# A change to a kernel

A Trainium2 kernel in raw Bass. Each change is traced through the code before it is run; then its result is given, and at the end why.

## The inputs

From the reference program:

~~~python
kernel_name = 'mk_macaron_d1_jaxref_r8_a7a9cc'
~~~

The reference program's inputs, by name, type and shape:

~~~text
L0_attn_x: float32 [8, 512, 128]
L0_attn_w_qkv: float32 [192, 128]
L0_attn_w_proj: float32 [128, 128]
L0_attn_q_gain: float32 [16]
L0_ffn_router_w: float32 [8, 128]
L0_ffn_rg: float32 [8, 128, 512]
L0_ffn_ru: float32 [8, 128, 512]
L0_ffn_rd: float32 [8, 512, 128]
L0_ffn_sg: float32 [128, 1024]
L0_ffn_su: float32 [128, 1024]
L0_ffn_sd: float32 [1024, 128]
~~~

## The kernel

This version passes the check below. Parts that the changes do not touch are left out, as marked.

~~~python
from contextlib import ExitStack
import numpy as np
import concourse.bass as bass
from concourse import mybir
F32 = mybir.dt.float32
F32R = mybir.dt.float32r
BF16 = mybir.dt.bfloat16
U32 = mybir.dt.uint32
ALU = mybir.AluOpType
ACT = mybir.ActivationFunctionType
AX = mybir.AxisListType.X
P = 128
BATCH, SEQ, DIM = 8, 512, 128
TILES = BATCH * SEQ // P
TPB = SEQ // P
CHUNKS = TILES // TPB
NE, TOPK = 8, 2
CAP = int(1.25 * BATCH * SEQ / NE)
ST = CAP // P
HALF = CAP // 2
SLOTS = NE * CAP
IR, IS = 4 * DIM, 8 * DIM
RT, SHT = IR // P, IS // P
NH, NKV, HD = 16, 4, 8
REP = NH // NKV
QKV = (NH + 2 * NKV) * HD
# ... lines 27 to 32 left out
SEG = SHT
assert SEG == 2 * RT
SU = CHUNKS * SEG
UNITS = SU + NE * SEG
AHEAD = 3
SPLITS = 4
# ... lines 39 to 49 stand in the diff
    c[:, C_ID:C_ID + P] = np.eye(P)
    c[:, C_BEFORE:C_BEFORE + P] = i[:, None] < i[None, :]
    c[:, C_MASK_KQ:C_MASK_KQ + P] = np.where(i[None, :] >= i[:, None], 0.0, MASKED)
# ... lines 53 to 56 left out
    sin = np.sin(ang).astype(np.float32).reshape(TPB, P, HD // 2).transpose(1, 0, 2)
    c[:, C_COS:C_COS + 32] = np.concatenate([cos, cos], -1).reshape(P, 32)
    c[:, C_SIN:C_SIN + 32] = np.concatenate([sin, -sin], -1).reshape(P, 32)
# ... lines 60 to 66 stand in the diff
    return c
def late(i, than):
    return not isinstance(i, int) or i >= than
class Steps:
    def __init__(self, eng, sem, start=0):
        self.eng, self.sem, self.at, self.k = eng, sem, start, 0
    def done(self, instruction):
        self.k += 1
        return instruction.then_inc(self.sem, 1)
    def wait(self):
        self.eng.wait_ge(self.sem, self.at + self.k)
    def link(self, instruction):
        self.done(instruction)
        self.wait()
    def enter(self, i, per):
        self.first, self.per = self.at + self.k, per
# ... lines 83 to 86 left out
def bcast(ap, n):
    return ap.unsqueeze(len(ap.shape)).broadcast_to(list(ap.shape) + [n])
def bcast_at(ap, axis, n):
    shape = list(ap.shape)
    return ap.unsqueeze(axis).broadcast_to(shape[:axis] + [n] + shape[axis:])
def build(nc, x_in, consts, w_qkv, w_proj, gain, router_t, rg, ru, rd, sg, su, sd, out):
    with ExitStack() as ctx:
        def sb(name, shape, dt=F32, stack=ctx):
            return stack.enter_context(nc.sbuf_tensor(name, shape, dt))
        def sem(name):
            return ctx.enter_context(nc.semaphore(name))
        xn_dram = nc.dram_tensor("xn_rows", [TILES * P, ROW], F32, kind="Internal").ap()
        y_dram = [nc.dram_tensor(f"y_rows_{f}", [TILES * P + SLOTS, DIM], F32, kind="Internal").ap() for f in range(2)]
        ps = ctx.enter_context(nc.psum_tensor("ps", [P, 8, 512], F32))
        x = sb("x", [P, TILES, DIM])
        cst = sb("cst", [P, C_END])
# ... lines 103 to 108 left out
        gain20 = sb("gain20", [P, NH + NKV])
        wqkv_t = sb("wqkv_t", [P, QKV])
        wproj_t = sb("wproj_t", [P, DIM])
        sg_s = [sb(f"sg_{p}", [P, IS], F32R) for p in ("hi", "lo")]
# ... lines 113 to 131 stand in the diff
        dve_at = [0]
        def refine(mine, dve, y, v, t):
            mine.link(dve.tensor_tensor(t, y, y, ALU.mult))
            mine.link(dve.tensor_tensor(t, t, v, ALU.mult))
            mine.link(dve.tensor_scalar(t, t, -0.5, 1.5, ALU.mult, ALU.add))
            return dve.tensor_tensor(y, y, t, ALU.mult)
# ... lines 138 to 147 left out
        def ffn(f):
            with ExitStack() as tmp:
                t_ = lambda n, sh, dt=F32: sb(f"{n}_{f}", sh, dt, tmp)
                xn = t_("xn", [P, XR, TPB, DIM])
                xt = [t_("xt_hi", [P, TILES * P], F32R), t_("xt_lo", [P, TILES * P], F32R)]
                s_ = t_("silu", [P, 2, 512])
# ... lines 154 to 168 stand in the diff
                by_e = lambda ap: ap.rearrange("p (t e) -> p t e", e=NE)
                by_ke = lambda ap: ap.rearrange("p (k t e) -> p k t e", k=TOPK, e=NE)
# ... lines 171 to 185 stand in the diff
                    by_w = lambda ap: ap.rearrange("p (a d) -> p a d", d=DIM)
                    tern["wneg"], tern["wabs"] = by_w(second[:, 0:384]), by_w(second[:, 384:768])
                    tern["wb"], tern["wdf"] = by_w(second[:, 768:960].bitcast(BF16)), by_w(second[:, 960:1152].bitcast(BF16))
                PD, LG, PT = 4, 5, 6
                wide = ps[:, PT:PT + 2, :].rearrange("p b c -> p (b c)")[:, 0:CAP]
                parts = ((0, 0), (0, 1), (1, 0))
# ... lines 192 to 207 stand in the diff
                    def _(sp):
                        rg_v = rg.rearrange("e h i -> h e i")
                        ru_v = ru.rearrange("e h i -> h e i")
                        rd_v = rd.rearrange("e (t p) d -> p e t d", p=P)
                        xn_v = xn_dram.rearrange("(t p) r -> p t r", p=P)
# ... lines 213 to 219 stand in the diff
                                sp.wait_ge(S["w_low_d"], (NE - 2) * f + e - 3)
                            sp.dma_start(wraw[u][:, 0, :], rg_v[:, e, :]).then_inc(s_wraw[u], 16)
                            sp.dma_start(wraw[u][:, 1, :], ru_v[:, e, :]).then_inc(s_wraw[u], 16)
                            sp.dma_start(wraw[u][:, 2, :].rearrange("p (t d) -> p t d", d=DIM), rd_v[:, e]).then_inc(s_wraw[u], 16)
                        def store_y(c):
                            sp.wait_ge(S["x_added"], C0 + c + 1)
                            sp.dma_start(y_v[:, TPB * c:TPB * (c + 1), :], x[:, TPB * c:TPB * (c + 1), :]).then_inc(S["y_stored"], 16)
                        if f == 0:
                            x_v = x_in.rearrange("(t p) d -> p t d", p=P)
# ... lines 229 to 240 stand in the diff
                        store_y(0)
                        sp.wait_ge(S["weighted"], f + 1)
# ... lines 243 to 248 stand in the diff
                            weights(e)
# ... lines 250 to 257 stand in the diff
                                sp.dma_start(out[i * rows:(i + 1) * rows, :].rearrange("(p r) d -> p (r d)", p=P),
                                             y_dram[f][i * rows:(i + 1) * rows, :].rearrange("(p r) d -> p (r d)", p=P))\
                                    .then_inc(S["out_stored"], 16)
                            sp.wait_ge(S["out_stored"], 64)
                    @block.gpsimd
                    def _(pool):
# ... lines 264 to 305 stand in the diff
                                pool.wait_ge(S["xn_stored"], 16 * CHUNKS * (f + 1))
                                pool.wait_ge(S["wd_stored"], 16 * (f + 1))
                            pool.wait_ge(S["gu_made"], U0 + PACE + j)
                            pool.indirect_dma_start(
                                out=xg[:, j, :], out_offset=None, in_=xn_dram,
# ... lines 311 to 319 stand in the diff
                                pool.wait_ge(S["y_stored"], 16 * CHUNKS * (f + 1))
                                pool.wait_ge(S["lists_kept"], f + 1)
                            else:
                                pool.wait_ge(S["added"], 16 * (f * NJ + ST * e))
                            for s in range(ST):
                                if e < NE - 1:
                                    pool.wait_ge(S["gu_made"], U0 + min(UNITS, SU + SEG * (e + 1) + AHEAD + s + 2))
                                j = ST * e + s
                                pool.indirect_dma_start(
                                    out=y_dram[f], out_offset=bass.IndirectOffsetOnAxis(sidx[:, j:j + 1], 0),
# ... lines 330 to 361 stand in the diff
                        def exponential():
                            act.wait_ge(S["exp_in"], f + 1)
                            act.activation(pr, lg, ACT.Exp).then_inc(S["exp_out"], 1)
                        def silu(n):
                            act.wait_ge(S["gu_made"], U0 + n + 1)
# ... lines 367 to 374 left out
                        def keep(s, half=0):
                            last = SEG * s + (SEG if s < CHUNKS else RT * (half + 1))
                            act.wait_ge(S["down_done"], U0 + last)
                            if half == 0 and s >= 2:
                                before = s - 2
# ... lines 380 to 383 left out
                        def high_rows(e):
# ... lines 385 to 387 left out
                            act.copy(xgt[e % 2][0], wide).then_inc(S["xg_hi"], 1)
                        def high_weights(e, part):
                            act.wait_ge(s_wraw[e % 2], 48 * (f * (NE // 2) + e // 2 + 1))
                            act.wait_ge(S["gu_made" if part == 0 else "down_done"], U0 + SU + SEG * (e - 1))
                            rows = slice(0, 2) if part == 0 else slice(2, 3)
                            act.copy(ws[e % 2][0][:, rows, :], wraw[e % 2][:, rows, :])\
# ... lines 394 to 407 stand in the diff
                            if n % SEG == 6 and n > SU:
                                keep(n // SEG, 0)
                            if n % SEG == 5 and SU - SEG < n < UNITS - SEG:
# ... lines 411 to 419 left out
                    def _(dve):
                        mine = Steps(dve, S["dve_steps"], dve_at[0])
                        if f == 0:
                            for t in range(TILES):
                                if t % (TILES // 4) == 0:
                                    dve.wait_ge(s_x[t // (TILES // 4)], 16)
                                last = dve.bn_stats(st[:, t, :], x[:, t, :])
# ... lines 427 to 436 stand in the diff
                            last.then_inc(S["xn_dve"], 1)
                        def low_x(c):
# ... lines 439 to 445 stand in the diff
                                                           in1=stat[:, 6, :], op0=ALU.mult, op1=ALU.mult))
# ... lines 447 to 453 stand in the diff
                            dve.tensor_copy(mask_qk[:], cst[:, C_MASK_QK:C_MASK_QK + P]).then_inc(S["consts_b"], 1)
                        ekey = bcast_at(cst[:, C_EKEY:C_EKEY + NE], 1, TILES)
                        pos = by_e(ps[:, LG, 256:512])
# ... lines 457 to 459 left out
                            mine.link(dve.tensor_tensor(key, key, ekey, ALU.mult))
                        def pick(k):
# ... lines 462 to 470 stand in the diff
                                mine.link(dve.tensor_reduce(sm[:, 3, :], lg, AX, ALU.max))
                                dve.tensor_tensor(lg, lg, bcast(sm[:, 3, :], NE), ALU.subtract).then_inc(S["exp_in"], 1)
                            elif n == 10:
# ... lines 474 to 497 left out
                            elif n == 17:
# ... lines 499 to 517 stand in the diff
                                mine.link(dve.scalar_tensor_tensor(out=lists[:, 0, :], in0=lists[:, 1, :], scalar=float(P),
                                                                   in1=lists[:, 0, :], op0=ALU.mult, op1=ALU.add))
                                dve.tensor_scalar(gidx[:], lists[:, 0, :], -float(P), 0.0, ALU.add, ALU.max).then_inc(S["listed"], 1)
# ... lines 521 to 524 left out
                        def ternary(i):
# ... lines 526 to 549 left out
                            elif i == 10:
# ... lines 551 to 565 stand in the diff
                                xc = x[:, TPB * s:TPB * (s + 1), :]
                                dve.scalar_tensor_tensor(out=xc, in0=ps[:, PT, :].rearrange("p (t d) -> p t d", d=DIM), scalar=0.5,
                                                         in1=xc, op0=ALU.mult, op1=ALU.add).then_inc(S["x_added"], 1)
                            else:
                                e = s - CHUNKS
                                dve.wait_ge(S["eo_turned"], E0 + e + 1)
                                if e >= 2:
                                    dve.wait_ge(S["added"], 16 * (f * NJ + ST * (e - 1)))
                                dve.tensor_tensor(eon[e % 2], wide.rearrange("p (s d) -> p s d", d=DIM),
                                                  bcast(xg[:, ST * e:ST * (e + 1), DIM + e], DIM), ALU.mult).then_inc(S["eo_made"], 1)
                        def low_rows(e):
# ... lines 577 to 606 stand in the diff
                    @block.tensor
                    def _(pe):
# ... lines 609 to 615 stand in the diff
                                mm = pe.transpose(ps[:, PT + c % 2, j * P:(j + 1) * P], xn[:, c % XR, j, :], ident)
                            mm.then_inc(S["xt_turned"], 1)
                        def logits(c):
                            pe.wait_ge(S["xt_lo"], C0 + c + 1)
                            if f == 0 and c == 0:
                                pe.wait_ge(S["shared_low"], 1)
                            for t in range(TPB * c, TPB * (c + 1)):
                                for j, (a, b) in enumerate(parts):
                                    mm = pe.matmul(ps[:, LG, t * NE:(t + 1) * NE], xt[b][:, t * P:(t + 1) * P], rw_s[a][:],
                                                   start=(j == 0), stop=(j == len(parts) - 1))
                            mm.then_inc(S["lg_made"], 1)
                        def counts():
# ... lines 628 to 632 left out
                            for t in range(TILES - 1):
                                rest = TILES - 1 - t
                                mm = pe.matmul(by_e(ps[:, LG, 256:512])[:, t + 1:, :], ones_b[:], bcast_at(msk[:, t, :], 1, rest),
                                               start=False, stop=(t == TILES - 2))
# ... lines 637 to 646 stand in the diff
                        def gate_up(n):
                            e, k = divmod(n - SU, SEG)
                            if n >= SU:
                                half, t = divmod(k, RT)
                                weights = [[w[:, j, t * P:(t + 1) * P] for w in ws[e % 2]] for j in range(2)]
# ... lines 652 to 658 left out
                            else:
                                c, k = divmod(n, SEG)
                                weights = [[w[:, k * P:(k + 1) * P] for w in ww] for ww in (sg_s, su_s)]
# ... lines 662 to 666 left out
                            for bank, w in enumerate(weights):
                                for j, (a, b) in enumerate(parts):
                                    mm = pe.matmul(ps[:, 2 * (n % 2) + bank, 0:width(n)], w[a], rhs[b], start=(j == 0),
                                                   stop=(j == len(parts) - 1))
                            mm.then_inc(S["gu_made"], 1)
                        def down(n):
                            e, k = divmod(n - SU, SEG)
                            if n >= SU:
# ... lines 675 to 680 left out
                                elif t == 0 and half == 0:
                                    pe.wait_ge(S["kept"], K0 + CHUNKS)
                                n_t = RT
                            else:
                                half, (c, t), n_t = 0, divmod(n, SEG), SEG
# ... lines 686 to 691 stand in the diff
                            for j, (a, b) in enumerate(parts):
                                mm = pe.matmul(ps[:, PD + half, 0:width(n)], w[a], hs[b][:, n % SPLITS, 0:width(n)],
                                               start=(t == 0 and j == 0), stop=(t == n_t - 1 and j == len(parts) - 1))
                            mm.then_inc(S["down_done"], 1)
                        def turn_result(s):
# ... lines 697 to 705 left out
                            for j in range((4 if s < CHUNKS else ST)):
                                mm = pe.transpose(wide[:, j * P:(j + 1) * P], dt_[s % 2][:, j * P:(j + 1) * P], ident)
                            mm.then_inc(S["dt_turned" if s < CHUNKS else "eo_turned"], 1)
                        def turn_rows(e):
# ... lines 710 to 719 left out
                            for j in range(ST):
                                mm = pe.transpose(wide[:, j * P:(j + 1) * P], xg[:, ST * e + j, 0:DIM], ident)
# ... lines 722 to 747 left out
        def attention():
# ... lines 749 to 755 left out
            with ExitStack() as tmp:
                t_ = lambda n, sh, dt=F32: sb(f"a_{n}", sh, dt, tmp)
                HK = NH + NKV
# ... lines 759 to 785 left out
                BO, BM, BX = 4, 5, 6
# ... lines 787 to 836 left out
                NEG_AT = 17
# ... lines 838 to 899 left out
                        def norm(b, p):
                            if late(b, EARLY):
                                pool.wait_ge(A["ms_made"], b + 1)
                                mine.link(pool.tensor_tensor(ms[:, 2, :], ms[:, 1, :], neg_half[:, 0:TPB * HK], ALU.pow))
                                pool.tensor_tensor(rs[:], ms[:, 2, :].rearrange("p (t h) -> p t h", h=HK),
                                                   bcast_at(gain20[:], 1, TPB), ALU.mult).then_inc(A["rs_made"], 1)
# ... lines 906 to 978 left out
                        def norm(b, p):
                            if not late(b, EARLY):
                                act.wait_ge(A["ms_made"], b + 1)
                                act.activation(ms[:, 2, :], ms[:, 0, :], ACT.Sqrt).then_inc(A["roots_made"], 1)
# ... lines 983 to 1014 left out
                        def norm(b, p):
                            if not late(b, EARLY):
                                dve.wait_ge(A["roots_made"], b + 1)
                                mine.link(refine(mine, dve, ms[:, 2, :], ms[:, 1, :], ms[:, 0, :]))
                                dve.tensor_tensor(rs[:], ms[:, 2, :].rearrange("p (t h) -> p t h", h=HK),
                                                  bcast_at(gain20[:], 1, TPB), ALU.mult).then_inc(A["rs_made"], 1)
# ... lines 1021 to 1214 left out
~~~

## The check

Each version is built for the chip and then run in the instruction-level simulator with its race detector on. The run must end, and the outputs must be finite and agree with the reference within bounds. A version can fail by a data race, a semaphore race, a deadlock, NaN or inf, wrong values, a read of memory that it has not written, or a refusal by the build. The simulator fills memory that was never written with NaN and refuses most reads of bytes that still belong to an earlier tile. The race detector takes semaphore waits and drains, with what follows from them, as order. Queue order serves between TensorE's matmuls and transposes, except in the row-tile case below; on another engine it does not order a compute instruction's write after an earlier compute instruction's read, whatever the distance. It also counts as data races, when nothing orders them, two engines on one PSUM bank and 32-partition quadrant, reads included; two matmuls from different row tiles of one tiling mode into one bank and quadrant; and two Pool instructions in which different Q7 cores both read or both write the same 16 partitions, the cores being counted from each operand's start partition. A wait on an engine's compute instruction covers its earlier compute instructions. Most reads of SBUF or PSUM bytes last written under another tensor's name are refused, padding included.

## Change 1, to the kernel above

~~~diff
--- before.py
+++ after.py
@@ -39,11 +39,12 @@
 NJ = NE * ST
 ROW = DIM + NE
 XR = 3
-LIST = 31
-PACE = LIST + 2
+WHOLE = range(SEG, 3 * SEG)
+LIST = 25
+PACE = LIST + 3
 C_ID, C_BEFORE, C_MASK_KQ, C_MASK_QK, C_COS, C_SIN, C_EKEY, C_EOFF = 0, 128, 256, 384, 512, 544, 576, 584
-C_COL, C_J, C_T1, C_PART, C_SPARE = 592, 720, 760, 792, 793
-C_END = 833
+C_COL, C_T1, C_PART, C_SPARE = 592, 720, 752, 753
+C_END = 793
 def constants():
     c = np.zeros((P, C_END), np.float32)
     i = np.arange(P)
@@ -60,7 +61,6 @@
     c[:, C_EKEY:C_EKEY + NE] = NE - np.arange(NE)
     c[:, C_EOFF:C_EOFF + NE] = CAP * np.arange(NE)
     c[:, C_COL:C_COL + P] = np.arange(P)
-    c[:, C_J:C_J + NJ] = P * np.arange(NJ)
     c[:, C_T1:C_T1 + TILES] = 1 + np.arange(TILES)
     c[:, C_PART] = i
     c[:, C_SPARE:C_SPARE + NJ] = TILES * P + P + P * np.arange(NJ)[None, :] + i[:, None]
@@ -113,19 +113,22 @@
         su_s = [sb(f"su_{p}", [P, IS], F32R) for p in ("hi", "lo")]
         sd_s = [sb(f"sd_{p}", [P, SHT, DIM], F32R) for p in ("hi", "lo")]
         rw_s = [sb(f"rw_{p}", [P, NE], F32R) for p in ("hi", "lo")]
+        sd_f = sb("sd_f", [P, SHT, DIM])
         neg_half = sb("neg_half", [P, TPB * (NH + NKV)])
+        tile_b = sb("tile_b", [P, TILES], BF16)
         st = sb("st", [P, TILES, 6])
         stat = sb("stat", [P, 8, TILES])
         mean, rstd, rms2 = stat[:, 0, :], stat[:, 1, :], stat[:, 2, :]
         S = {n: sem(n) for n in (
-            "stats_made", "root_made", "rstd_made", "xn_dve", "xn_pool", "xt_turned", "xt_hi", "xt_lo", "lg_made",
+            "stats_made", "root_made", "rstd_made", "xn_dve", "xn_act", "xt_turned", "xt_hi", "xt_lo", "lg_made",
             "exp_in", "exp_out", "routed", "counted", "weighted", "slots_made", "cols_made", "rows_made", "listing",
-            "listed", "lists_kept", "gu_made", "silu_made", "h_made", "h_hi", "lo_dve", "lo_pool", "down_done",
-            "kept", "dt_turned", "x_added", "xg_turned", "xg_hi", "xg_lo", "w_first", "w_high", "w_high_gu", "w_high_d", "w_low_gu", "w_low_d",
+            "listed", "lists_kept", "gu_made", "silu_made", "h_made", "h_hi", "lo_made", "down_done",
+            "kept", "dt_turned", "x_added", "xg_turned", "xg_hi", "xg_lo", "w_first", "w_first_high", "w_high_gu", "w_high_d", "w_low_gu", "w_low_d",
             "eo_turned", "eo_made", "dve_steps", "rows_measured",
-            "few_loaded", "shared_loaded", "shared_high", "shared_low", "tern_steps", "tern_made", "tern_turned", "tern_kept",
-            "set_up", "consts_b", "xn_stored", "wd_stored", "y_stored", "added", "x_back", "out_stored",
+            "few_loaded", "rest_loaded", "shared_loaded", "shared_high", "shared_low", "tern_steps", "tern_made", "tern_turned", "tern_kept",
+            "set_up", "consts_b", "xn_stored", "wd_stored", "y_stored", "added", "out_stored",
         )}
+        s_back = [sem(f"x_back_{c}") for c in range(CHUNKS)]
         s_x = [sem(f"x_loaded_{i}") for i in range(4)]
         s_wraw = [sem(f"expert_weights_loaded_{u}") for u in range(2)]
         s_xg = [sem(f"expert_rows_gathered_{e}") for e in range(NE)]
@@ -154,15 +157,17 @@
                 h_ = t_("h", [P, SPLITS, 512])
                 hs = [t_("h_hi", [P, SPLITS, 512], F32R), t_("h_lo", [P, SPLITS, 512], F32R)]
                 dt_ = [t_(f"dt{u}", [P, CAP]) for u in range(2)]
-                wraw = [t_(f"wraw{u}", [P, 3, IR]) for u in range(2)]
+                wraw2 = t_("wraw", [P, 2, 3, IR])
+                wraw = [wraw2[:, u, :, :] for u in range(2)]
+                count_b = wraw2[:].rearrange("p u j i -> p (u j i)")[:, 0:2048].bitcast(BF16).rearrange("p (c t) -> p c t", t=TILES)
                 ws = [[t_(f"w{p}{u}", [P, 3, IR], F32R) for p in ("hi", "lo")] for u in range(2)]
                 lists = t_("lists", [P, 2, NJ])
                 gidx = t_("gidx", [P, NJ], U32)
                 sidx = t_("sidx", [P, NJ], U32)
                 first = t_("first", [P, NJ * ROW])
                 xg = first[:].rearrange("p (j r) -> p j r", r=ROW)
-                col1 = first[:, 0:4096].bitcast(BF16).rearrange("p (k t c) -> p k t c", k=TOPK, c=P)
-                row1 = first[:, 4096:4096 + 1280].bitcast(BF16).rearrange("p (k t j) -> p k t j", k=TOPK, j=NJ)
+                col1 = first[:, 0:4096].bitcast(BF16).rearrange("p (k c t) -> p k c t", k=TOPK, c=P)
+                row1 = first[:, 4096:4096 + 1280].bitcast(BF16).rearrange("p (k j t) -> p k j t", k=TOPK, j=NJ)
                 second = t_("second", [P, 3904])
                 xgt = [[t_(f"xgt{p}{u}", [P, CAP], F32R)[:] for p in ("hi", "lo")] for u in range(2)]
                 eon = [second[:, u * CAP:(u + 1) * CAP].rearrange("p (s d) -> p s d", d=DIM) for u in range(2)]
@@ -171,15 +176,16 @@
                 tables = xn[:].rearrange("p r j d -> p (r j d)")
                 lg, pr, key, slot = (by_e(tables[:, 256 * i:256 * (i + 1)]) for i in range(4))
                 oh = by_ke(tables[:, 1024:1536])
-                fields = second[:, 0:2560].bitcast(BF16).rearrange("p (k t a j) -> p k t a j", k=TOPK, t=TILES, a=2)
+                fields = second[:, 0:2560].bitcast(BF16).rearrange("p (k a j t) -> p k a j t", k=TOPK, t=TILES, a=2)
                 key2 = by_ke(second[:, 2560:3072])
                 msk = by_e(second[:, 3072:3200].bitcast(BF16))
                 wd = by_e(second[:, 3200:3456])
                 sm = second[:, 3456:3840].rearrange("p (i t) -> p i t", t=TILES)
-                whole = second[:, 3840:3904].bitcast(U32).rearrange("p (k t) -> p k t", k=TOPK)
-                wk, place, inner, outer = sm[:, 4:6, :], sm[:, 6:8, :], sm[:, 8:10, :], sm[:, 10:12, :]
+                wk, place = sm[:, 4:6, :], sm[:, 6:8, :]
+                bits = sm[:, 8:12, :].bitcast(U32).rearrange("p (a k) t -> p a k t", a=2)
+                digits = second[:, 3840:3904].bitcast(BF16).rearrange("p (a k t) -> p a k t", a=2, k=TOPK)
                 if f == 0:
-                    raw_g, raw_u, raw_d = first[:, 0:IS], first[:, IS:2 * IS], first[:, 2 * IS:3 * IS].rearrange("p (t d) -> p t d", d=DIM)
+                    raw_g, raw_u = first[:, 0:IS], first[:, IS:2 * IS]
                     raw_r = t_("raw_r", [P, NE])
                     wn = t_("wn", [P, 3, DIM])
                     tern = {n: t_(n, [P, 3, 2], dt) for n, dt in (("wsc", F32), ("wscb", BF16), ("wthr", F32))}
@@ -192,16 +198,15 @@
                 U0, C0, E0 = f * UNITS, f * CHUNKS, f * NE
                 K0 = f * (CHUNKS + 2 * NE)
                 width = lambda n: 512 if n < SU else HALF
-                POOL_LOW = range(7, 19)
-                n_pool = len(POOL_LOW)
+                n_split = UNITS - len(WHOLE)
                 def wait_low(eng, n):
-                    if n in POOL_LOW:
-                        eng.wait_ge(S["lo_pool"], f * n_pool + n - POOL_LOW.start + 1)
-                    else:
-                        before = n - max(0, min(n, POOL_LOW.stop) - POOL_LOW.start)
-                        eng.wait_ge(S["lo_dve"], f * (UNITS - n_pool) + before + 1)
+                    eng.wait_ge(S["lo_made"], f * n_split + n - max(0, min(n, WHOLE.stop) - WHOLE.start) + 1)
+                def high_count(n):
+                    return f * n_split + n - max(0, min(n, WHOLE.stop) - WHOLE.start) + 1
                 def wait_xn(eng, c):
-                    eng.wait_ge(*((S["xn_dve"], 2 * f + c + 1) if c < 2 else (S["xn_pool"], (CHUNKS - 2) * f + c - 1)))
+                    eng.wait_ge(S["xn_dve"], C0 + c + 1)
+                    if c >= 2:
+                        eng.wait_ge(S["xn_act"], (CHUNKS - 2) * f + c - 1)
                 kept_of = lambda s: K0 + s + 1 if s < CHUNKS else K0 + CHUNKS + 2 * (s - CHUNKS) + 2
                 with nc.Block() as block:
                     @block.sync
@@ -213,7 +218,9 @@
                         y_v = y_dram[f][0:TILES * P, :].rearrange("(t p) d -> p t d", p=P)
                         def weights(e):
                             u = e % 2
-                            if 2 <= e < 4:
+                            if e < 2:
+                                sp.wait_ge(S["cols_made"], 2 * (f + 1))
+                            elif e < 4:
                                 sp.wait_ge(S["w_first"], 2 * f + e - 1)
                             elif e >= 4:
                                 sp.wait_ge(S["w_low_gu"], (NE - 2) * f + e - 3)
@@ -229,12 +236,12 @@
                             for i in range(4):
                                 part = slice(i * TILES // 4, (i + 1) * TILES // 4)
                                 sp.dma_start(x[:, part, :], x_v[:, part, :]).then_inc(s_x[i], 16)
-                            for to, what in ((cst[:], consts), (wn[:, 0, :], w_qkv[0:P, :]), (wn[0:64, 1, :], w_qkv[P:QKV, :]),
+                            sp.dma_start(cst[:], consts).then_inc(S["few_loaded"], 16)
+                            sp.wait_ge(S["shared_loaded"], 64)
+                            for to, what in ((wn[:, 0, :], w_qkv[0:P, :]), (wn[0:64, 1, :], w_qkv[P:QKV, :]),
                                              (wn[64:P, 1, :], w_qkv[0:64, :]), (wn[:, 2, :], w_proj),
                                              (gain20[:, 0:NH], gain.partition_broadcast(P))):
-                                sp.dma_start(to, what).then_inc(S["few_loaded"], 16)
-                        for e in range(2):
-                            weights(e)
+                                sp.dma_start(to, what).then_inc(S["rest_loaded"], 16)
                         for c in range(CHUNKS):
                             wait_xn(sp, c)
                             sp.dma_start(xn_v[:, TPB * c:TPB * (c + 1), 0:DIM], xn[:, c % XR, :, :]).then_inc(S["xn_stored"], 16)
@@ -243,6 +250,9 @@
                         sp.dma_start(xn_v[:, :, DIM:ROW], wd).then_inc(S["wd_stored"], 16)
                         for c in range(1, CHUNKS):
                             store_y(c)
+                            if c == 1:
+                                weights(0)
+                                weights(1)
                             if c in (3, 4):
                                 weights(c - 1)
                         for e in range(4, NE):
@@ -250,8 +260,9 @@
                         sp.wait_ge(S["added"], 16 * NJ * (f + 1))
                         if f == 0:
                             for c in range(CHUNKS):
-                                sp.dma_start(x[:, TPB * c:TPB * (c + 1), :], y_v[:, TPB * c:TPB * (c + 1), :]).then_inc(S["x_back"], 16)
-                                sp.wait_ge(S["x_back"], 16 * (c + 1))
+                                sp.dma_start(x[:, TPB * c:TPB * (c + 1), :], y_v[:, TPB * c:TPB * (c + 1), :]).then_inc(s_back[c], 16)
+                            for c in range(CHUNKS):
+                                sp.wait_ge(s_back[c], 16)
                         else:
                             rows = TILES * P // 4
                             for i in range(4):
@@ -264,42 +275,21 @@
                         if f == 0:
                             pool.memset(neg_half[:], -0.5)
                             pool.memset(ones_b[:], 1.0)
-                            pool.memset(gain20[:, NH:], 1.0).then_inc(S["set_up"], 1)
+                            pool.memset(gain20[:, NH:], 1.0)
+                            pool.wait_ge(S["few_loaded"], 16)
+                            pool.tensor_copy(tile_b[:], cst[:, C_T1:C_T1 + TILES])
                             for i, (lo, raw, hi) in enumerate(((rw_s[1], raw_r, rw_s[0]), (sg_s[1], raw_g, sg_s[0]),
-                                                               (su_s[1], raw_u, su_s[0]), (sd_s[1], raw_d, sd_s[0]))):
+                                                               (su_s[1], raw_u, su_s[0]), (sd_s[1], sd_f, sd_s[0]))):
                                 pool.wait_ge(S["shared_high"], i + 1)
                                 pool.tensor_tensor(lo[:], raw[:], hi[:], ALU.subtract).then_inc(S["shared_low"], 1)
-                        def norm(c):
-                            pool.wait_ge(S["rstd_made"], f + 1)
-                            if c >= XR:
-                                pool.wait_ge(S["xt_turned"], C0 + c - XR + 1)
-                                pool.wait_ge(S["xn_stored"], 16 * (C0 + c))
-                            for j in range(TPB):
-                                t = TPB * c + j
-                                last = pool.tensor_scalar(xn[:, c % XR, j, :], x[:, t, :], stat[:, 0, t:t + 1], stat[:, 1, t:t + 1],
-                                                          ALU.subtract, ALU.mult)
-                            last.then_inc(S["xn_pool"], 1)
-                        def low(n):
-                            pool.wait_ge(S["h_hi"], U0 + n + 1)
-                            if n >= SPLITS:
-                                pool.wait_ge(S["down_done"], U0 + n - SPLITS + 1)
-                            pool.tensor_tensor(hs[1][:, n % SPLITS, :], h_[:, n % SPLITS, :], hs[0][:, n % SPLITS, :], ALU.subtract)\
-                                .then_inc(S["lo_pool"], 1)
-                        def columns():
-                            pool.wait_ge(S["slots_made"], f + 1)
-                            if f == 0:
-                                pool.wait_ge(S["few_loaded"], 96)
-                            for k in range(TOPK):
-                                for t in range(TILES):
-                                    one = pool.tensor_scalar(col1[:, k, t, :], cst[:, C_COL:C_COL + P], inner[:, k, t:t + 1], None,
-                                                             ALU.is_equal)
-                                    if t % 16 == 15:
-                                        one.then_inc(S["cols_made"], 1)
+                        pool.tensor_copy(count_b, bcast(cst[:, C_COL:C_COL + P], TILES)).then_inc(S["set_up"], 1)
                         def first_weights(e):
                             pool.wait_ge(s_wraw[e], 48 * (f * (NE // 2) + 1))
-                            pool.tensor_copy(ws[e][0][:], wraw[e][:]).then_inc(S["w_high"], 1)
-                            pool.wait_ge(S["w_high"], 2 * f + e + 1)
-                            pool.tensor_tensor(ws[e][1][:], wraw[e][:], ws[e][0][:], ALU.subtract).then_inc(S["w_first"], 1)
+                            pool.tensor_copy(ws[e][0][:], wraw[e][:]).then_inc(S["w_first_high"], 1)
+                            pool.wait_ge(S["w_first_high"], 2 * f + e + 1)
+                            for i in range(3):
+                                last = pool.tensor_tensor(ws[e][1][:, i, :], wraw[e][:, i, :], ws[e][0][:, i, :], ALU.subtract)
+                            last.then_inc(S["w_first"], 1)
                         def gather(j):
                             if j == 0:
                                 pool.wait_ge(S["listed"], f + 1)
@@ -311,9 +301,9 @@
                                 in_offset=bass.IndirectOffsetOnAxis(gidx[:, j:j + 1], 0), bounds_check=TILES * P - 1, oob_is_err=False,
                             ).then_inc(s_xg[j // ST], 16)
                         def split_low(e):
-                            pool.wait_ge(S["w_high_gu"], (NE - 2) * f + e - 1)
-                            pool.tensor_tensor(ws[e % 2][1][:, 0:2, :], wraw[e % 2][:, 0:2, :], ws[e % 2][0][:, 0:2, :], ALU.subtract)\
-                                .then_inc(S["w_low_gu"], 1)
+                            pool.wait_ge(S["w_high_d"], (NE - 2) * f + e - 1)
+                            pool.tensor_tensor(ws[e % 2][1][:, 2, :], wraw[e % 2][:, 2, :], ws[e % 2][0][:, 2, :], ALU.subtract)\
+                                .then_inc(S["w_low_d"], 1)
                         def add_rows(e):
                             pool.wait_ge(S["eo_made"], E0 + e + 1)
                             if e == 0:
@@ -330,32 +320,39 @@
                                     in_=eon[e % 2][:, s, :], in_offset=None, bounds_check=TILES * P + SLOTS - 1, oob_is_err=True,
                                     compute_op=ALU.add,
                                 ).then_inc(S["added"], 16)
-                        for c in range(2, CHUNKS):
-                            norm(c)
-                        for n in POOL_LOW:
-                            low(n)
-                        columns()
+                                if s == 1 and e + 3 < NE:
+                                    split_low(e + 3)
                         for e in range(2):
                             first_weights(e)
                         for j in range(NJ):
                             gather(j)
+                        split_low(2)
                         for e in range(NE):
-                            if e + 2 < NE:
-                                split_low(e + 2)
                             add_rows(e)
                     @block.scalar
                     def _(act):
                         if f == 0:
-                            for to, what in ((raw_r[:], router_t), (raw_g[:], sg), (raw_u[:], su),
-                                             (raw_d[:], sd.rearrange("(t p) d -> p t d", p=P))):
+                            act.dma_start(raw_r[:], router_t).then_inc(S["shared_loaded"], 16)
+                            act.wait_ge(s_x[1], 16)
+                            for to, what in ((raw_g, sg), (raw_u, su), (sd_f[:], sd.rearrange("(t p) d -> p t d", p=P))):
                                 act.dma_start(to, what).then_inc(S["shared_loaded"], 16)
                             act.wait_ge(S["shared_loaded"], 64)
-                            for hi, raw in ((rw_s[0], raw_r), (sg_s[0], raw_g), (su_s[0], raw_u), (sd_s[0], raw_d)):
+                            for hi, raw in ((rw_s[0], raw_r), (sg_s[0], raw_g), (su_s[0], raw_u), (sd_s[0], sd_f)):
                                 act.copy(hi[:], raw[:]).then_inc(S["shared_high"], 1)
                         act.wait_ge(S["stats_made"], 2 * f + 1)
                         act.activation(rstd, stat[:, 3, :], ACT.Sqrt).then_inc(S["root_made"], 1)
                         act.wait_ge(S["stats_made"], 2 * f + 2)
                         act.activation(rms2, stat[:, 5, :], ACT.Sqrt).then_inc(S["root_made"], 1)
+                        def norm(c):
+                            act.wait_ge(S["rstd_made"], f + 1)
+                            if c >= XR:
+                                act.wait_ge(S["xt_turned"], C0 + c - XR + 1)
+                                act.wait_ge(S["xn_stored"], 16 * (C0 + c - XR + 1))
+                            for j in range(2):
+                                t = TPB * c + j
+                                last = act.activation(xn[:, c % XR, j, :], x[:, t, :], ACT.Identity, bias=stat[:, 3, t:t + 1],
+                                                      scale=stat[:, 1, t:t + 1])
+                            last.then_inc(S["xn_act"], 1)
                         def high_x(c):
                             act.wait_ge(S["xt_turned"], C0 + c + 1)
                             act.copy(xt[0][:, c * 512:(c + 1) * 512], ps[:, PT + c % 2, :]).then_inc(S["xt_hi"], 1)
@@ -394,14 +391,17 @@
                                 .then_inc(S["w_high_gu" if part == 0 else "w_high_d"], 1)
                         for n in range(UNITS + 3):
                             if n == 0:
+                                norm(2)
                                 high_x(0)
                             if n + 1 < CHUNKS:
                                 high_x(n + 1)
+                            if n + 3 < CHUNKS:
+                                norm(n + 3)
                             if n < UNITS:
                                 silu(n)
                             if n == 9:
                                 exponential()
-                            if 1 <= n <= UNITS:
+                            if 1 <= n <= UNITS and n - 1 not in WHOLE:
                                 high(n - 1)
                             if n % SEG == 2 and n > SEG:
                                 keep(n // SEG - 1, int(n >= SU + SEG))
@@ -427,10 +427,14 @@
                             mine.link(last)
                         join_stats(dve, mine, S["stats_made"])
                         dve.wait_ge(S["root_made"], 2 * f + 1)
-                        refine(mine, dve, rstd, stat[:, 6, :], stat[:, 7, :]).then_inc(S["rstd_made"], 1)
-                        dve.wait_ge(S["rstd_made"], f + 1)
+                        mine.link(refine(mine, dve, rstd, stat[:, 6, :], stat[:, 7, :]))
+                        dve.scalar_tensor_tensor(out=stat[:, 3, :], in0=mean, scalar=-1.0, in1=rstd, op0=ALU.mult, op1=ALU.mult)\
+                           .then_inc(S["rstd_made"], 1)
                         def norm(c):
-                            for j in range(TPB):
+                            if c >= XR:
+                                dve.wait_ge(S["xt_turned"], C0 + c - XR + 1)
+                                dve.wait_ge(S["xn_stored"], 16 * (C0 + c - XR + 1))
+                            for j in range(0 if c < 2 else 2, TPB):
                                 t = TPB * c + j
                                 last = dve.tensor_scalar(xn[:, c % XR, j, :], x[:, t, :], stat[:, 0, t:t + 1], stat[:, 1, t:t + 1],
                                                          ALU.subtract, ALU.mult)
@@ -439,7 +443,7 @@
                             dve.wait_ge(S["xt_hi"], C0 + c + 1)
                             dve.tensor_tensor(xt[1][:, c * 512:(c + 1) * 512], ps[:, PT + c % 2, :],
                                               xt[0][:, c * 512:(c + 1) * 512], ALU.subtract).then_inc(S["xt_lo"], 1)
-                        for c in range(2):
+                        for c in range(3):
                             norm(c)
                         mine.link(dve.tensor_tensor(stat[:, 6, :], rstd, rstd, ALU.mult))
                         mine.link(dve.scalar_tensor_tensor(out=stat[:, 7, :], in0=stat[:, 4, :], scalar=1.0 / DIM,
@@ -447,7 +451,7 @@
                         mine.link(dve.tensor_scalar(stat[:, 6, :], stat[:, 7, :], EPS_RMS, None, ALU.add))
                         dve.reciprocal(stat[:, 5, :], stat[:, 6, :]).then_inc(S["stats_made"], 1)
                         if f == 0:
-                            dve.wait_ge(S["few_loaded"], 96)
+                            dve.wait_ge(S["few_loaded"], 16)
                             dve.tensor_copy(ident_b[:], cst[:, C_ID:C_ID + P])
                             dve.tensor_copy(before_b[:], cst[:, C_BEFORE:C_BEFORE + P])
                             dve.tensor_copy(mask_kq[:], cst[:, C_MASK_KQ:C_MASK_KQ + P])
@@ -462,9 +466,10 @@
                             mine.link(dve.tensor_reduce(sm[:, 2, :], key, AX, ALU.max))
                             mine.link(dve.tensor_tensor(oh[:, k, :, :], bcast(sm[:, 2, :], NE), ekey, ALU.is_equal))
                         def route(n):
-                            if n == 8:
+                            if n == 4:
                                 dve.wait_ge(S["root_made"], 2 * f + 2)
                                 mine.link(refine(mine, dve, rms2, stat[:, 6, :], stat[:, 7, :]))
+                            elif n == 8:
                                 dve.wait_ge(S["lg_made"], C0 + CHUNKS)
                                 dve.wait_ge(S["xn_stored"], 16 * CHUNKS * (f + 1))
                                 mine.link(dve.tensor_tensor(lg, by_e(ps[:, LG, 0:256]), bcast(rms2, NE), ALU.mult))
@@ -499,19 +504,23 @@
                                 dve.wait_ge(S["weighted"], f + 1)
                                 mine.link(dve.tensor_tensor(key2, oh, bcast_at(slot, 1, TOPK), ALU.mult))
                                 mine.link(dve.tensor_reduce(place, key2, AX, ALU.add))
-                                mine.link(dve.tensor_copy(whole, place))
-                                mine.link(dve.tensor_scalar(whole, whole, P - 1, None, ALU.bitwise_and))
-                                dve.tensor_copy(inner, whole).then_inc(S["slots_made"], 1)
-                                mine.link(dve.tensor_tensor(outer, place, whole, ALU.subtract))
-                            elif n in (18, 19):
-                                k = n - 18
-                                mine.link(dve.tensor_tensor(row1[:, k, :, :], bcast_at(cst[:, C_J:C_J + NJ], 1, TILES),
-                                                            bcast(outer[:, k, :], NJ), ALU.is_equal))
-                            elif n in (20, 21):
-                                k = n - 20
-                                dve.tensor_scalar(fields[:, k, :, 0, :], row1[:, k, :, :], cst[:, C_PART:C_PART + 1], None, ALU.mult)
-                                dve.tensor_tensor(fields[:, k, :, 1, :], row1[:, k, :, :], bcast(cst[:, C_T1:C_T1 + TILES], NJ), ALU.mult)\
+                            elif n == 18:
+                                mine.link(dve.tensor_copy(bits[:, 1, :, :], place))
+                                mine.done(dve.tensor_scalar(bits[:, 0, :, :], bits[:, 1, :, :], P - 1, None, ALU.bitwise_and))
+                                mine.link(dve.tensor_scalar(bits[:, 1, :, :], bits[:, 1, :, :], 7, None, ALU.logical_shift_right))
+                                mine.link(dve.tensor_copy(digits, bits))
+                                dve.wait_ge(S["set_up"], f + 1)
+                            elif n in (19, 20):
+                                k = n - 19
+                                mine.link(dve.tensor_tensor(row1[:, k, :, :], count_b[:, 0:NJ, :], bcast_at(digits[:, 1, k, :], 1, NJ),
+                                                            ALU.is_equal))
+                                dve.tensor_scalar(fields[:, k, 0, :, :], row1[:, k, :, :], cst[:, C_PART:C_PART + 1], None, ALU.mult)
+                                dve.tensor_tensor(fields[:, k, 1, :, :], row1[:, k, :, :], bcast_at(tile_b[:], 1, NJ), ALU.mult)\
                                    .then_inc(S["rows_made"], 1)
+                            elif n in (21, 22):
+                                k = n - 21
+                                dve.tensor_tensor(col1[:, k, :, :], count_b, bcast_at(digits[:, 0, k, :], 1, P), ALU.is_equal)\
+                                   .then_inc(S["cols_made"], 1)
                             elif n == LIST + 1:
                                 dve.wait_ge(S["listing"], f + 1)
                                 mine.link(dve.tensor_copy(lists[:], ps[:, 7, 0:2 * NJ].rearrange("p (a j) -> p a j", a=2)))
@@ -551,15 +560,17 @@
                                 dve.tensor_copy(wn[:], wb[:]).then_inc(S["tern_made"], 1)
                         def hidden(n):
                             dve.wait_ge(S["silu_made"], U0 + n + 1)
-                            if n >= SPLITS:
+                            if n - SPLITS in WHOLE:
+                                dve.wait_ge(S["down_done"], U0 + n - SPLITS + 1)
+                            elif n >= SPLITS:
                                 wait_low(dve, n - SPLITS)
                             w = width(n)
                             dve.tensor_tensor(h_[:, n % SPLITS, 0:w], ps[:, 2 * (n % 2) + 1, 0:w], s_[:, n % 2, 0:w], ALU.mult)\
                                 .then_inc(S["h_made"], 1)
                         def low(n):
-                            dve.wait_ge(S["h_hi"], U0 + n + 1)
+                            dve.wait_ge(S["h_hi"], high_count(n))
                             w, r = width(n), n % SPLITS
-                            dve.tensor_tensor(hs[1][:, r, 0:w], h_[:, r, 0:w], hs[0][:, r, 0:w], ALU.subtract).then_inc(S["lo_dve"], 1)
+                            dve.tensor_tensor(hs[1][:, r, 0:w], h_[:, r, 0:w], hs[0][:, r, 0:w], ALU.subtract).then_inc(S["lo_made"], 1)
                         def receive(s):
                             if s < CHUNKS:
                                 dve.wait_ge(S["dt_turned"], C0 + s + 1)
@@ -577,30 +588,34 @@
                             dve.wait_ge(S["xg_hi"], E0 + e + 1)
                             dve.tensor_tensor(xgt[e % 2][1], wide, xgt[e % 2][0], ALU.subtract).then_inc(S["xg_lo"], 1)
                         def low_weights(e):
-                            dve.wait_ge(S["w_high_d"], (NE - 2) * f + e - 1)
-                            dve.tensor_tensor(ws[e % 2][1][:, 2, :], wraw[e % 2][:, 2, :], ws[e % 2][0][:, 2, :], ALU.subtract)\
-                               .then_inc(S["w_low_d"], 1)
+                            dve.wait_ge(S["w_high_gu"], (NE - 2) * f + e - 1)
+                            dve.tensor_tensor(ws[e % 2][1][:, 0:2, :], wraw[e % 2][:, 0:2, :], ws[e % 2][0][:, 0:2, :], ALU.subtract)\
+                               .then_inc(S["w_low_gu"], 1)
                         for n in range(UNITS + 4):
                             if n == 0:
                                 low_x(0)
                             if n + 1 < CHUNKS:
                                 low_x(n + 1)
+                            if n + 3 < CHUNKS:
+                                norm(n + 3)
                             if n < UNITS:
                                 hidden(n)
-                            if 1 <= n <= UNITS and n - 1 not in POOL_LOW:
+                            if 1 <= n <= UNITS and n - 1 not in WHOLE:
                                 low(n - 1)
                             route(n)
+                            if f == 0 and n == 40:
+                                dve.wait_ge(S["rest_loaded"], 80)
                             if f == 0 and 40 <= n <= 50:
                                 ternary(n - 40)
                             if n % SEG == 3 and n > SEG:
                                 receive(n // SEG - 1)
                             if n % SEG == 5 and SU - SEG < n < UNITS - SEG:
                                 low_rows((n - SU) // SEG + 1)
-                                if (n - SU) // SEG + 1 >= 2:
-                                    low_weights((n - SU) // SEG + 1)
+                            if n % SEG == 2 and SU < n < UNITS - SEG and (n - SU) // SEG + 1 >= 2:
+                                low_weights((n - SU) // SEG + 1)
                         if f == 0:
                             for c in range(CHUNKS):
-                                dve.wait_ge(S["x_back"], 16 * (c + 1))
+                                dve.wait_ge(s_back[c], 16)
                                 for t in range(TPB * c, TPB * (c + 1)):
                                     dve.bn_stats(st[:, t, :], x[:, t, :]).then_inc(S["rows_measured"], 1)
                         dve_at[0] = mine.at + mine.k
@@ -609,7 +624,7 @@
                         def turn_x(c):
                             wait_xn(pe, c)
                             if f == 0 and c == 0:
-                                pe.wait_ge(S["few_loaded"], 96)
+                                pe.wait_ge(S["few_loaded"], 16)
                             if c >= 2:
                                 pe.wait_ge(S["xt_lo"], C0 + c - 1)
                             for j in range(TPB):
@@ -637,10 +652,10 @@
                             mm.then_inc(S["counted"], 1)
                         def list_slots(part):
                             k, h = divmod(part, 2)
-                            pe.wait_ge(S["cols_made"], 4 * f + part + 1)
+                            pe.wait_ge(S["cols_made"], 2 * f + k + 1)
                             pe.wait_ge(S["rows_made"], 2 * f + k + 1)
                             for t in range(16 * h, 16 * (h + 1)):
-                                mm = pe.matmul(ps[:, 7, 0:2 * NJ], col1[:, k, t, :], fields[:, k, t, :, :].rearrange("p a j -> p (a j)"),
+                                mm = pe.matmul(ps[:, 7, 0:2 * NJ].rearrange("p (a j) -> p a j", a=2), col1[:, k, :, t], fields[:, k, :, :, t],
                                                start=(part == 0 and t == 0), stop=(part == 3 and t == TILES - 1))
                             if part == 3:
                                 mm.then_inc(S["listing"], 1)
@@ -686,6 +701,13 @@
                                 w = [w[:, t, :] for w in sd_s]
                                 if f == 0 and n == 0:
                                     pe.wait_ge(S["shared_low"], 4)
+                                if n in WHOLE:
+                                    if t == 0:
+                                        pe.wait_ge(S["kept"], K0 + c)
+                                    pe.wait_ge(S["h_made"], U0 + n + 1)
+                                    pe.matmul(ps[:, PD, :], sd_f[:, t, :], h_[:, n % SPLITS, :], start=(t == 0), stop=(t == SEG - 1))\
+                                      .then_inc(S["down_done"], 1)
+                                    return
                                 if t == 0 and c > 0:
                                     pe.wait_ge(S["kept"], K0 + c)
                             wait_low(pe, n)
~~~

### Trace

1. Hunks in order.
- Constants: WHOLE = 8..23, LIST 31→25, PACE 28, C_J dropped, C_END 793.
- `sd_f` (4 KiB) and `tile_b` are added. Semaphores `xn_act`, `lo_made`, `w_first_high`, `rest_loaded` and `x_back_c` are new.
- `wraw2` is one tensor and `count_b` overlays it. `col1`, `row1` and `fields` get new layouts; `bits` and `digits` are new.
- `wait_low`, `high_count` and `wait_xn` are recounted.
- SP: expert weights load later, after `cols_made`; the small loads are split between `few_loaded` and `rest_loaded`; x comes back on four-chunk-style separate semaphores, one per chunk.
- Pool: norm, low and columns are removed, `count_b` is added, and `split_low` now does the down weights.
- ScalarE: half of norm for c≥2 is added; high skips WHOLE.
- VectorE: norm for every chunk, interleaved; route is rewritten with digits; `low_weights` does gate/up.
- TensorE: strided list operands, and an fp32 down matmul for WHOLE.

2. Counts. SEG = 8, SU = 64, UNITS = 128, `n_split` = 112. For n=7 the wait is 8; for n=24 it is 24-16+1 = 9, the ninth increment of `lo_made`; for n=127 it is 112. `high_count` is the same formula, and `high` skips the same sixteen units. These agree.

3. Do the WHOLE units read ready data? `pe.wait_ge(S["h_made"], U0 + n + 1)` covers `h_`. For `sd_f`, ScalarE waits `shared_loaded` 64, Pool waits `shared_high` 4, and TensorE waits `shared_low` 4 at n=0. Reuse of `h_` at n=12..27 waits `down_done` of n-3, the count for unit n-4. fp32 operands into PSUM fp32 are legal. Closed.

4. Space. CAP = 640, NJ = 40. Persistent: x 16384, cst 3172, gain20 80, wqkv/wproj 1280, shared splits 24576, rw 64, sd_f 4096, neg_half 384, tile_b 64, st 768, stat 1024, in all 51892. Ffn f=0: xn 6144, xt 32768, silu 4096, h 8192, hs 16384, dt 5120, wraw 12288, ws 24576, lists and indices 640, first 21760, second 15616, xgt 10240, raw_r and wn 1568, tern 60, in all 159452. The sum is 211344. Lines 103 to 108 are left out; five bf16 [128,128] tables would add 1280, giving 212624 against about 208 KiB. It is tight, and the printed lines show no overflow.

5. `count_b` in `wraw2`. Pool writes it before `set_up`, VectorE waits `set_up` f+1 at n=18, and `weights(0)` waits `cols_made` 2(f+1), which follows the last VectorE read. The same `set_up` wait follows Pool's reads of `raw_g` and `raw_u` in `first`, so the `col1` writes are covered.

6. The list matmuls use `col1[:, k, :, t]` (128 columns, step 32) and `fields[:, k, :, :, t]` (2 by 40), with output 80 fp32 in bank 7. Start is only at part 0, t=0. The shapes match. The placement of `list_slots` is left out. How dropped slots are coded is also left out, so the values there stay open.

7. Norm and the ring of three. For c=3 both engines now run `wait_ge(S["xn_stored"], 16 * (C0 + c - XR + 1))`, which is 16 at f=0. Before the change the wait was 16*(C0+c) = 48. Which stores can be in flight at that wait? VectorE runs norm(0), norm(1), norm(2) and ScalarE runs norm(2), none of them waiting for a store. SP then does `wait_xn(sp, c)` and `sp.dma_start(...).then_inc(S["xn_stored"], 16)` for c = 0, 1, 2 with no completion wait between them. Up to three DMAs therefore feed one semaphore while the waiter asks for 16.

8. Could something else order store 1 after that wait? Store 1 needs only `xn_dve` 2, which comes before norm(3) on VectorE. `xt_turned` 1 says TensorE read chunk 0 and says nothing of the stores. The Trainium skill's DMA page states that two DMAs in flight sharing one semaphore can satisfy the lower count with the later DMA's engine increments, and that completion is not FIFO per issuing engine. So 16 can be reached by a mix of stores 0, 1 and 2 while chunk 0 is still being read out of `xn[:, 0]`. The old 16*c asked for every store issued so far, because store c itself needs norm(c).

9. Middle and last trips. c=4 waits 32, with store 2 already issued and store 3 possibly issued once both halves of norm(3) are done. c=7 waits 80, with stores 5 and 6 possible in flight. The fault repeats, and again at f=1. Other partial waits: `few_loaded` 16 has one DMA; `rest_loaded` 80 is its full five; `s_back[c]` has one each; `s_wraw` takes 48 per round. None of those is ambiguous.

10. Route at n=18. `mine.done(dve.tensor_scalar(bits[:, 0, :, :], bits[:, 1, :, :], P - 1, ...bitwise_and))` reads `bits[:, 1]` and is not waited for. The next instruction writes `bits[:, 1]` in place by the shift. `done` only counts; the wait comes after the shift. The check does not let the VectorE queue order a write after an earlier read, so this may be a second fault, a data race, reached at unit 18.

11. Weights. `first_weights` orders the copy and subtraction through `w_first_high`. `split_low(e)` waits `w_high_d` and `low_weights(e)` waits `w_high_gu`, matching the swapped halves. `weights(e)` for e≥4 waits `w_low_gu` and `w_low_d`.

12. Ranking. Both faults stand on every schedule, if the one on `bits` is one. The `xn_stored` wait comes at n=0, in norm(3), long before route(18), and it also takes the guard off the overwrite of xn. The forecast is a semaphore race on `xn_stored`, with the VectorE write-after-read on `bits` as the next candidate.

Verdict before the run: it fails with a semaphore race (chance of passing: 4 in 100).

### Result

The version failed with a semaphore race.

~~~text
SemaphoreRace: Activation (I-557) waits for semaphore $153 xn_stored >= 16, which can be met by SP (I-64) (incremented it to 16) and also by SP (I-66) (incremented it to 32): on hardware the wait may pass after either.
~~~

## Trying a fix

Steps 7 and 8 found it: ScalarE's `norm(3)` wait on `xn_stored` for 16 is Activation (I-557); SP (I-64) and (I-66) are two stores already issuable. `16 * (C0 + c)` counts every issuable store, on both engines. Step 10's `bits` overwrite gets a wait as well.

~~~diff
--- before.py
+++ after.py
@@ -348,5 +348,5 @@
                             if c >= XR:
                                 act.wait_ge(S["xt_turned"], C0 + c - XR + 1)
-                                act.wait_ge(S["xn_stored"], 16 * (C0 + c - XR + 1))
+                                act.wait_ge(S["xn_stored"], 16 * (C0 + c))
                             for j in range(2):
                                 t = TPB * c + j
@@ -434,5 +434,5 @@
                             if c >= XR:
                                 dve.wait_ge(S["xt_turned"], C0 + c - XR + 1)
-                                dve.wait_ge(S["xn_stored"], 16 * (C0 + c - XR + 1))
+                                dve.wait_ge(S["xn_stored"], 16 * (C0 + c))
                             for j in range(0 if c < 2 else 2, TPB):
                                 t = TPB * c + j
@@ -507,5 +507,5 @@
                             elif n == 18:
                                 mine.link(dve.tensor_copy(bits[:, 1, :, :], place))
-                                mine.done(dve.tensor_scalar(bits[:, 0, :, :], bits[:, 1, :, :], P - 1, None, ALU.bitwise_and))
+                                mine.link(dve.tensor_scalar(bits[:, 0, :, :], bits[:, 1, :, :], P - 1, None, ALU.bitwise_and))
                                 mine.link(dve.tensor_scalar(bits[:, 1, :, :], bits[:, 1, :, :], 7, None, ALU.logical_shift_right))
                                 mine.link(dve.tensor_copy(digits, bits))
~~~

Store c needs this chunk's `norm(c)` from both engines, so no uncounted store can precede either wait. Store c-1 needs only `norm(c-1)`, issued earlier on each engine, so no cycle forms. `link` and `done` advance the count alike, so `dve_steps` stays aligned, and space is unchanged. The remaining risk is a fault hidden behind this one: the left-out `silu`, `high` and list placement could have leaned on the removed splits or the old LIST. A pass is likely. Chance of passing: 77 in 100.

The patched version passed the check.

The run confirms that the patched waits pass the check; the patched version was not run on a chip. The patch cures the race but over-orders: `norm(c)` now also waits for stores c-2 and c-1 of other slots, giving up that overlap. No message asks for the `bits` wait. "needs only `norm(c-1)`" is false: SP also passes earlier waits, none of which waits for `norm(c)`. The `silu`, `high` and list-placement risks were guesses at left-out lines.

## Why change 1 failed

The rule comes from the message and from the Trainium skill's DMA page: only the full count says that data landed, and two DMAs in flight on one semaphore can fill the lower count with a mix. Before the change, the count of all issued stores protected the ring slot in Pool's `norm`. A chip could be harmed, since `norm(3)` could overwrite `xn[:, 0]` while store 0 still reads it. The run did not show wrong rows in `xn_dram`.

The trace in hindsight. Steps 7 and 8 decided it, with the right wait, the right counts and the right protection in the old code.
Step 1 is wrong only in the words "four-chunk-style": `s_back` has CHUNKS = 8 semaphores, one per chunk as the step also says.
Step 4 is false: "neg_half 384"; it is 4 × 20 × 4 = 320 bytes, so the subtotal is 51828, the sum 211280, and 212560 with the assumed 1280 from left-out lines. It still fits.
Step 8's "needs only `xn_dve` 2" leaves out SP's earlier waits.
Step 9's "already issued" claims too much: no printed line orders SP's issue of store 2 before the wait of `norm(4)`, though it can be issued by then.
Step 10's "a second fault, a data race" is not shown: no message names `bits`, and the patched version adds the wait there. Step 12's "Both faults stand on every schedule" is not shown for `bits` either. That says nothing of a chip.
The result leaves no doubt about space. The pass also clears the list layout of step 6 for the check, though its placement rested on left-out lines.

To carry over. For a wait for at least a count on a shared DMA semaphore, look at every increment that the wait does not count. It is safe when it is ordered after the wait, or after the increments that the wait counted; it can race when it is ordered after neither, as store 1 was. Here waiting again for every store issued so far made the count exact, at the price of order that the ring slot does not need.
